# A change to a kernel

A Trainium2 kernel in raw Bass. Each change is traced through the code before it is run; then its result is given, and at the end why.

## The inputs

From the reference program:

~~~python
kernel_name = 'mk_seq_preln_d1_jaxref_r8_2d3d94'
_drawn_inputs = setup_inputs
def setup_inputs(seed: int=0):
    np.random.seed(seed)
    _w = jnp.asarray
    def _L0_attn_setup():
        import jax, jax.numpy as jnp
        import numpy as np
        N_HEADS = 16
        ROPE_BASE = 10000.0
        def _rope_tables(seq_len, d_head, dtype):
            inv_freq = 1.0 / ROPE_BASE ** (jnp.arange(0, d_head, 2, dtype=jnp.float32) / d_head)
            t = jnp.arange(seq_len, dtype=jnp.float32)
            freqs = t[:, None] * inv_freq[None, :]
            return (jnp.cos(freqs).astype(dtype), jnp.sin(freqs).astype(dtype))
        def _apply_rope(x, cos, sin):
            half = x.shape[-1] // 2
            x1, x2 = (x[..., :half], x[..., half:])
            return jnp.concatenate([x1 * cos - x2 * sin, x2 * cos + x1 * sin], axis=-1)
        key = jax.random.key(seed)
        k1, k2, k3 = jax.random.split(key, 3)
        d_model = 128
        x = jax.random.normal(k1, (2, 256, d_model), dtype=jnp.float32)
        w_qkv = jax.random.normal(k2, (d_model, 3 * d_model), dtype=jnp.float32) * d_model ** (-0.5)
        w_out = jax.random.normal(k3, (d_model, d_model), dtype=jnp.float32) * d_model ** (-0.5)
        return {'x': x, 'w_qkv': w_qkv, 'w_out': w_out}
    _L0_attn_in = _L0_attn_setup()
    def _L0_ffn_setup():
        import jax, jax.numpy as jnp
        import numpy as np
        B, S, D = (8, 512, 128)
        E, R, K = (6, 16, 2)
        key = jax.random.key(seed)
        ks = jax.random.split(key, 9)
        sc = 0.02
        return {'x': jax.random.normal(ks[0], (B, S, D), jnp.float32), 'base_W': jax.random.normal(ks[1], (D, D), jnp.float32) * sc, 'base_b': jax.random.normal(ks[2], (D,), jnp.float32) * sc, 'shared_A': jax.random.normal(ks[3], (R, D), jnp.float32) * sc, 'shared_B': jax.random.normal(ks[4], (D, R), jnp.float32) * sc, 'routed_A': jax.random.normal(ks[5], (E, R, D), jnp.float32) * sc, 'routed_B': jax.random.normal(ks[6], (E, D, R), jnp.float32) * sc, 'router_W': jax.random.normal(ks[7], (E, D), jnp.float32) * sc, 'router_b': jax.random.normal(ks[8], (E,), jnp.float32) * sc}
    _L0_ffn_in = _L0_ffn_setup()
    _d = {'L0_attn_x': _L0_attn_in['x'], 'L0_attn_w_qkv': _L0_attn_in['w_qkv'], 'L0_attn_w_out': _L0_attn_in['w_out'], 'L0_ffn_base_W': _L0_ffn_in['base_W'], 'L0_ffn_base_b': _L0_ffn_in['base_b'], 'L0_ffn_shared_A': _L0_ffn_in['shared_A'], 'L0_ffn_shared_B': _L0_ffn_in['shared_B'], 'L0_ffn_routed_A': _L0_ffn_in['routed_A'], 'L0_ffn_routed_B': _L0_ffn_in['routed_B'], 'L0_ffn_router_W': _L0_ffn_in['router_W'], 'L0_ffn_router_b': _L0_ffn_in['router_b']}
    _x0 = _d['L0_attn_x']
    _d['L0_attn_x'] = jax.random.normal(jax.random.fold_in(jax.random.key(seed), 1), (1, 2048, 128), dtype=_x0.dtype)
    del _x0
    return _d
def setup_inputs(seed=0):
    import zlib
    import numpy as np
    out = dict(_drawn_inputs(seed))
    spreads = {}
    factors = {'L0_ffn_base_b': 2.956,
     'L0_ffn_shared_A': 3.329,
     'L0_ffn_shared_B': 3.351,
     'L0_ffn_routed_A': 4.586,
     'L0_ffn_routed_B': 4.614,
     'L0_ffn_router_W': 5.675,
     'L0_ffn_router_b': 8.0}
    for name, (base, spread) in spreads.items():
        noise = np.random.default_rng([zlib.crc32(name.encode()), seed]).standard_normal(out[name].shape)
        drawn = base * np.exp(spread * noise) if base else spread * noise
        out[name] = jnp.asarray(drawn.astype(out[name].dtype))
    for name, factor in factors.items():
        out[name] = (out[name] * factor).astype(out[name].dtype)
    return out
~~~

## The kernel

This version passes the check below. Parts that the changes do not touch are left out, as marked.

~~~python
from contextlib import ExitStack
import concourse.bass as bass
import numpy as np
from concourse import mybir
F32 = mybir.dt.float32
BF16 = mybir.dt.bfloat16
I32 = mybir.dt.int32
ALU = mybir.AluOpType
ACT = mybir.ActivationFunctionType
AX = mybir.AxisListType
P = 128
S = 2048
D = 128
H = 16
DH = D // H
NP = H // 2
HALF = NP * DH // 2
CH = 512
NC = S // CH
HALF_CH = CH // 2
TC = CH // P
NT = S // P
GH = 4
NG = H // GH
SQ = 32
TQ = CH // SQ
E, R = 6, 16
RD = R + E * R
SCALE = DH ** -0.5
EPS = 1e-5
BOUND = 60.0
MASKED = -3.0e38
ONE_ONE = float(np.array([0x3F803F80], np.uint32).view(np.float32)[0])
SLOTS = ((0, 0), (0, 1), (1, 0), (1, 1), (0, 2), (2, 0))
SHIFT = len(SLOTS)
SHIFT_ROWS = 3
SPAN = DH
SIDE = P // 2
K_ORDER = sorted((part, slot) for slot, (part, _) in enumerate(SLOTS))
Q_ORDER = sorted((part, slot) for slot, (_, part) in enumerate(SLOTS))
FIRST_BY_SP = (("K", 0), ("K", 1), ("K", 2), ("Q", 0), ("K", 3), ("K", 4), ("Q", 5))
FIRST_BY_ACT = (("Q", 1), ("Q", 3), ("Q", 4))
FIRST_BY_POOL = (("Q", 2), ("K", 5))
ROOT = 0.375 ** 0.2
NS = 3
NPB = 8
LAG = 5
PREPS = ((0, 2), (2, 2), (4, 4), (8, 4), (12, 4))
PIECES = ((0, 2), (2, 2), (4, 4), (8, 4), (12, 2), (14, 2))
FINISHES = ((0, 4), (4, 4), (8, 4), (12, 2), (14, 2))
NPREP, NPIECE, NFINISH = len(PREPS), len(PIECES), len(FINISHES)
NEW_PREP = {next(i for i, (at, n) in enumerate(PIECES) if at + n > t0): p for p, (t0, _) in enumerate(PREPS)}
FINISH_OF = [next(f for f, (t0, n) in enumerate(FINISHES) if t0 <= at < t0 + n) for at, _ in PIECES]
SWAPPED_PREPS = 3
def group_work(t0, tiles):
    if tiles == 4:
        return ([[("full", kt, (0,)), ("full", kt, (1,))] for kt in range(t0 + 1)]
                + [[("ends", t0 + 1, (0,)), ("ends", t0 + 1, (1,))], [("mid", t0 + 2, (0, 1))]])
    wide = [("wide", kt, (0, 1)) for kt in range(t0 + 1)] + [("half", t0 + 1, (0, 1))]
    return [wide[n:n + 2] for n in range(0, len(wide), 2)]
def plan():
    units, blocks = [], []
    for i, (t0, tiles) in enumerate(PIECES):
        for g in range(NG):
            work = group_work(t0, tiles)
            for n, members in enumerate(work):
                mine = list(range(len(units), len(units) + len(members)))
                for kind, kt, pairs in members:
                    units.append(dict(i=i, g=g, kind=kind, kt=kt, pairs=pairs, diagonal=kt >= t0, block=len(blocks)))
                blocks.append(dict(i=i, g=g, units=mine, first=n == 0, last=n == len(work) - 1,
                                   diagonal=any(units[u]["diagonal"] for u in mine)))
    return units, blocks
UNITS, BLOCKS = plan()
MASKS_THROUGH = [sum(u["diagonal"] for u in UNITS[:n + 1]) for n in range(len(UNITS))]
FIRST_UNIT = [next(n for n, u in enumerate(UNITS) if u["i"] == i) for i in range(NPIECE)]
NEW_KEYS_UNIT = {next(n for n, u in enumerate(UNITS) if u["i"] == i and u["diagonal"]): p for i, p in NEW_PREP.items()}
def blocks_by_unit():
    due = {}
    for b, block in enumerate(BLOCKS):
        due.setdefault(block["units"][-1] + LAG, []).append(b)
    return due
def pieces(unit_kind):
    return {"full": [(0, 0, CH, 0)],
            "ends": [(0, P, CH - P, 0), (2, CH - P, P, CH - P)],
            "mid": [(0, 2 * P, 2 * P, 0)],
            "wide": [(0, 0, 2 * P, 0)],
            "half": [(0, P, P, 0)]}[unit_kind]
def pair_step(unit_kind):
    return P if unit_kind == "half" else 2 * P
# ... lines 90 to 101 left out
FIRST_KEPT = ("Q1", "Q2", "BD", "B", "K1", "K2")
SECOND = ("T", "Q", "QS", "K", "KS", "Q1", "Q2", "BD", "B", "K1", "K2", "V")
LATER = ("L1", "L2", "L3", "T", "Q", "K", "Q1", "Q2", "BD", "B", "K1", "K2", "V")
FINISH = ("A", "O", "M1", "M2", "M3", "X", "R", "W1", "W2", "U", "F")
PRODUCT_JOBS = ("T", "Q", "QS", "K", "KS", "B", "V", "O", "X", "R", "U", "F")
MAKES_INPUT = ("L3", "BD", "A", "M3", "W2")
WARM = {"O": 8, "X": 16, "R": 3, "U": 16, "F": 3}
WARM_START = 16
WARM_BOUND = 3
WARM_FLAG = 1
ORDER = (
    [(name, 1) for name in FIRST_KEPT],
    [(name, 2) for name in SECOND],
# ... lines 115 to 119 left out
PLACES = (
# ... lines 121 to 127 left out
def schedule():
    jobs, at = [], {}
    for i, (mine, places) in enumerate(zip(ORDER, PLACES)):
        assert len(mine) == len(places)
        for job, place in zip(mine, places):
            at.setdefault(FIRST_UNIT[i] + place, []).append(len(jobs))
            jobs.append(job)
    tail = list(range(len(jobs), len(jobs) + len(FINISH)))
    jobs += [(name, NFINISH - 1) for name in FINISH]
    return jobs, at, tail
JOBS, JOBS_AT, TAIL_JOBS = schedule()
IS_PRODUCT = [name in PRODUCT_JOBS for name, _ in JOBS]
FEEDS = {max([m for m in range(n) if IS_PRODUCT[m] or JOBS[m][0] in MAKES_INPUT], default=None)
         for n in range(len(JOBS)) if IS_PRODUCT[n]} - {None}
PRODUCTS = [sum(IS_PRODUCT[:n + 1]) for n in range(len(JOBS))]
FED = [len([m for m in FEEDS if m < n]) for n in range(len(JOBS))]
def build(nc, x, w_qkv, rope_c, rope_s, w_out, w_down, w_up, w_base, router_b, ident, head_sum,
          own_side, lower, future, out):
    x_t = x.rearrange("(n p) d -> p n d", p=P)
    out_t = out.rearrange("(n p) d -> p n d", p=P)
    with ExitStack() as ctx:
        def sb(name, shape, dt=F32):
            return ctx.enter_context(nc.sbuf_tensor(name, shape, dt))
        def sem(name):
            return ctx.enter_context(nc.semaphore(name))
        wqkv = sb("wqkv", [P, 5, D])
        wout = sb("wout", [P, D])
        wdown = sb("wdown", [P, RD + E])
        wup = sb("wup", [RD + 1, D])
        wbase = sb("wbase", [P, D])
        rbias = sb("rbias", [P, E])
        idf = sb("idf", [P, P])
        idb = sb("idb", [P, P], BF16)
        hsum = sb("hsum", [P, H])
        low = sb("low", [P, E, E])
# ... lines 163 to 166 left out
        xs = sb("xs", [P, NT, D])
        kst = sb("kst", [P, NP, S], BF16)
# ... lines 169 to 175 left out
        att = sb("att", [P, 2, TQ, NG, DH])
# ... lines 177 to 182 left out
        mv = sb("mv", [P, 2, TC, 2])
        var = sb("var", [P, 2, TC])
        rstd = sb("rstd", [P, 2, TC])
# ... lines 186 to 192 left out
        ln = sb("ln", [P, TC, D])
        feat = sb("feat", [P, CH])
        lowT = sb("lowT", [P, TC, D])
        low_rank = sb("low_rank", [P, TC, P])
        lg = sb("lg", [P, TC, E])
        small = sb("small", [P, TC])
        chosen = sb("chosen", [P, TC])
        gate = sb("gate", [P, TC, E])
        above = sb("above", [P, TC, E, E])
        ties = sb("ties", [P, TC, E, E])
        rank = sb("rank", [P, TC, E])
        rmax = sb("rmax", [P, TC, H])
        mparts = sb("mparts", [P, TC, 2, SHIFT_ROWS, NP])
        mrest = sb("mrest", [P, TC, H])
        mbf = sb("mbf", [P, TC, H], BF16)
        mrow = sb("mrow", [2 * SHIFT_ROWS * NP, CH], BF16)
        ps = ctx.enter_context(nc.psum_tensor("ps", [P, NS, 2, CH], F32))
        po = ctx.enter_context(nc.psum_tensor("po", [P, CH], F32))
        pm = ctx.enter_context(nc.psum_tensor("pm", [P, CH], F32))
        def bank(n):
            return ps[:, 1, 0, :] if n == TAIL_JOBS[-1] else pm[:, :]
        def first_bank(p, name):
            which = ("Q", "QS", "K", "KS").index(name)
            return ps[:, 2 * p, which // 2, (which % 2) * HALF_CH:(which % 2 + 1) * HALF_CH]
        x_in = [sem(f"x_in{c}") for c in range(NC)]
        rope_in = [sem(f"rope_in{c}") for c in range(NC)]
        ident_in, qkv_in, const_in, ffn_in = sem("ident_in"), sem("qkv_in"), sem("const_in"), sem("ffn_in")
# ... lines 220 to 244 left out
        job_full = sem("job_full")
        scores_ready = sem("scores_ready")
        exp_ready = sem("exp_ready")
        masked = sem("masked")
        block_done = sem("block_done")
        o_free = sem("o_free")
        logits_ready = sem("logits_ready")
        logits_exp = sem("logits_exp")
        y_ready = sem("y_ready")
        stored = sem("stored")
        max_masks = [sem(f"max_masks{p}") for p in range(NPREP)]
        max_scores = [sem(f"max_scores{p}") for p in range(NPREP)]
        max_taken = [sem(f"max_taken{p}") for p in range(NPREP)]
        max_vec = [sem(f"max_vec{p}") for p in range(NPREP)]
        max_rows = [sem(f"max_rows{p}") for p in range(NPREP)]
        max_stacked = [sem(f"max_stacked{p}") for p in range(NPREP)]
        block = ctx.enter_context(nc.Block())
        def columns(p):
            return slice(PREPS[p][0] * P, (PREPS[p][0] + PREPS[p][1]) * P)
        def local(p):
            at = PREPS[p][0] % TC * P
            return slice(at, at + PREPS[p][1] * P)
        def chunk(p):
            return PREPS[p][0] // TC
        def turned_bank(p):
            return (pm, po)[p][:, 0:HALF_CH]
        def at_flag(engine, p):
            engine.wait_ge(flag_ready, p + 1)
            return engine.value_load(flag[0:1, p:p + 1], min_val=0, max_val=1)
        def newton(engine, then, v, r, s):
            for _ in range(3):
                then(engine.tensor_tensor(s, r, r, ALU.mult))
                then(engine.tensor_tensor(s, s, v, ALU.mult))
                then(engine.tensor_scalar(s, s, -0.5, 1.5, ALU.mult, ALU.add))
                then(engine.tensor_tensor(r, r, s, ALU.mult))
# ... lines 280 to 287 left out
        def inverse_sqrt(engine, then, at, nt):
            v, r, s = var[:, at, 0:nt], rstd[:, at, 0:nt], sq[:, at, 0:nt]
            then(engine.tensor_scalar(v, mv[:, at, 0:nt, 1], EPS, None, ALU.add))
            then(engine.tensor_scalar(r.bitcast(I32), v.bitcast(I32), -0.5, float(0x5F3759DF), ALU.mult, ALU.add))
            if engine is nc.gpsimd:
                newton(engine, then, v, r, s)
            else:
                third_order(engine, then, v, r, s)
        def normal_row(engine, dst, at, t, tile):
            return engine.tensor_scalar(dst, xs[:, tile, :], mv[:, at, t, 0:1], rstd[:, at, t:t + 1],
                                        ALU.subtract, ALU.mult)
        def side(stacked, e):
            return stacked[e * SIDE:(e + 1) * SIDE]
        def key_slot(r, p):
            return kst[r:P:SPAN, :, columns(p)]
        def query_slot(r, p):
            return qst[r:P:SPAN, :, columns(p)]
        def wait_for_fill(engine, p):
            if chunk(p) < NC - 1:
                engine.wait_ge(filled, 2 * chunk(p) + 2)
            else:
                engine.wait_ge(filled_last, 2)
        def wait_for_keys(engine, p):
            if p == 0:
                by_pool = sum(which == "K" for which, _ in FIRST_BY_POOL)
                engine.wait_ge(keys_in[0], 16 * (len(SLOTS) - by_pool))
                engine.wait_ge(keys_by_pool, 16 * by_pool)
            else:
                engine.wait_ge(keys_in[p], 16 * len(SLOTS))
# ... lines 317 to 336 left out
        def _(sp):
            def load_chunk(c):
                cols = slice(c * CH, (c + 1) * CH)
                sp.dma_start(xs[:, c * TC:(c + 1) * TC, :], x_t[:, c * TC:(c + 1) * TC, :]).then_inc(x_in[c], 16)
                if c == 0:
                    sp.dma_start(idf[:, :], ident).then_inc(ident_in, 16)
                    sp.dma_start(wqkv[:, :, :], w_qkv).then_inc(qkv_in, 16)
                sp.dma_start(cosT[:, c % 2, :], rope_c[:, cols]).then_inc(rope_in[c], 16)
                sp.dma_start(sinT[:, c % 2, :], rope_s[:, cols]).then_inc(rope_in[c], 16)
            def stack(p):
                wait_for_fill(sp, p)
                for part, r in Q_ORDER:
                    sp.wait_ge(query_parts, 3 * p + part + 1)
                    sp.dma_start(query_slot(r, p), parts[:, 1, part, local(p)]).then_inc(queries_in[p], 16)
                for part, r in K_ORDER:
                    sp.wait_ge(key_parts, 3 * p + part + 1)
                    sp.dma_start(key_slot(r, p), parts[:, 0, part, local(p)]).then_inc(keys_in[p], 16)
            def stack_maxima(p):
                n = PREPS[p][1] * P
                with sp.If(at_flag(sp, p) > 0):
                    sp.wait_ge(max_rows[p], 1)
                    for e in range(2):
                        sp.dma_start(qst[e * SIDE + SHIFT:e * SIDE + SHIFT + SPAN * SHIFT_ROWS:SPAN, :, columns(p)],
                                     mrow[e * SHIFT_ROWS * NP:(e + 1) * SHIFT_ROWS * NP, 0:n]).then_inc(max_stacked[p], 16)
                    sp.wait_ge(max_stacked[p], 32)
            def store(f):
                t0, nt = FINISHES[f]
                sp.wait_ge(y_ready, f + 1)
                sp.dma_start(out_t[:, t0:t0 + nt, :], xs[:, t0:t0 + nt, :]).then_inc(stored, 16)
            load_chunk(0)
            load_chunk(1)
            for dst, src in ((own, own_side), (hsum, head_sum), (fut, future)):
                sp.dma_start(dst[:, :], src).then_inc(const_in, 16)
            sp.dma_start(low[:, :, :], lower).then_inc(const_in, 16)
            first_stack(sp, sp.dma_start, FIRST_BY_SP, keys_in[0], queries_in[0])
            stack_maxima(0)
            stack(1)
            stack_maxima(1)
            for dst, src in ((wout, w_out), (wdown, w_down), (wup, w_up), (wbase, w_base), (rbias, router_b)):
                sp.dma_start(dst[:, :], src).then_inc(ffn_in, 16)
            stack(2)
            load_chunk(2)
            stack_maxima(2)
            stack(3)
            load_chunk(3)
            stack_maxima(3)
            store(0)
            stack(4)
            stack_maxima(4)
            for f in range(1, NFINISH):
                store(f)
            sp.wait_ge(stored, 16 * NFINISH)
        @block.gpsimd
        def _(pool):
            nc.gpsimd.memset(va[:, :, :, DH:DH + 1], 1.0).then_inc(zeroed, 1)
            steps = [0]
            def then(ins):
                steps[0] += 1
                ins.then_inc(pool_steps, 1)
                pool.wait_ge(pool_steps, steps[0])
            pool.wait_ge(moments_ready, 1)
            inverse_sqrt(nc.gpsimd, then, 1, TC)
            first_stack(pool, nc.gpsimd.dma_start, FIRST_BY_POOL, keys_by_pool, queries_by_pool)
            for t in range(TC):
                normal_row(nc.gpsimd, xn[:, 1, t, :], 1, t, TC + t).then_inc(second_rows, 1)
            for u, unit in enumerate(UNITS):
                if not unit["diagonal"]:
                    continue
                pool.wait_ge(exp_ready, u + 1)
                buf = pbuf[:, u % NPB, :]
                if unit["kind"] in ("mid", "wide"):
                    edges = [buf.rearrange("p (h q) -> p h q", h=4)[:, :, 0:P]]
                elif unit["kind"] == "half":
                    edges = [buf[:, e * CH:e * CH + 2 * P].rearrange("p (h q) -> p h q", h=2) for e in range(2)]
                else:
                    heads = buf.rearrange("p (h q) -> p h q", h=2)
                    edges = [heads[:, :, place:place + P] for _, _, _, place in pieces(unit["kind"])]
                for edge in edges:
                    ins = nc.gpsimd.affine_select(out=edge, in_=edge, compare_op=ALU.is_ge, fill=0.0, base=0,
                                                  pattern=[[0, edge.shape[1]], [1, P]], channel_multiplier=-1)
                ins.then_inc(masked, 1)
        @block.scalar
        def _(act):
            def fill_keys(c):
                nc.scalar.copy(kst[:, :, c * CH:(c + 1) * CH].bitcast(F32),
                               fillers[:, 0:1].unsqueeze(2).broadcast_to([P, NP, CH // 2])).then_inc(filled, 1)
            def fill_queries(c):
                nc.scalar.copy(qst[:, :, c * CH:(c + 1) * CH].bitcast(F32),
                               fillers[:, 1:2].unsqueeze(2).broadcast_to([P, NP, CH // 2])).then_inc(filled, 1)
            def turn(p):
                act.wait_ge(first_turned, p + 1)
                nc.scalar.copy(xnT[:, 0, local(p)], turned_bank(p)).then_inc(first_input, 1)
            def take_v(p):
                t0, nt = PREPS[p]
                act.wait_ge(first_v_full, p + 1)
                nc.scalar.copy(va[:, t0:t0 + nt, :, 0:DH],
                               turned_bank(p).rearrange("p (t h d) -> p t h d", t=nt, h=H)).then_inc(v_ready, 1)
            act.wait_ge(ones_set, 2)
            fill_keys(0)
            fill_queries(0)
            fill_keys(1)
            turn(0)
            turn(1)
            fill_queries(1)
            act.wait_ge(roped, 1)
            nc.scalar.copy(parts[:, 0, 0, local(0)], rot[:, 0, local(0)]).then_inc(key_parts, 1)
            take_v(0)
            act.wait_ge(roped, 2)
            nc.scalar.copy(parts[:, 1, 0, local(0)], rot[:, 1, local(0)]).then_inc(query_parts, 1)
            act.wait_ge(left_over, 1)
            nc.scalar.copy(parts[:, 0, 1, local(0)], rest[:, 0, local(0)]).then_inc(key_parts, 1)
            act.wait_ge(left_over, 2)
            nc.scalar.copy(parts[:, 1, 1, local(0)], rest[:, 1, local(0)]).then_inc(query_parts, 1)
            first_stack(act, nc.scalar.dma_start, FIRST_BY_ACT, None, queries_by_act)
            take_v(1)
            fill_keys(2)
            for u, unit in enumerate(UNITS):
                act.wait_ge(scores_ready, u + 1)
                if u >= NPB:
                    act.wait_ge(block_done, UNITS[u - NPB]["block"] + 1)
                width = 2 * P if unit["kind"] == "half" else CH
                probs = pbuf[:, u % NPB, :].rearrange("p (b q) -> p b q", b=2)
                nc.scalar.activation(probs[:, :, 0:width], ps[:, u % NS, :, 0:width],
                                     ACT.Exp, scale=SCALE).then_inc(exp_ready, 1)
                if u + 1 == FIRST_UNIT[1]:
                    fill_queries(2)
                for n in JOBS_AT.get(u, ()):
                    if JOBS[n][0] == "R":
                        nt = FINISHES[JOBS[n][1]][1]
                        act.wait_ge(logits_ready, JOBS[n][1] + 1)
                        nc.scalar.activation(gate[:, 0:nt, :], lg[:, 0:nt, :], ACT.Exp).then_inc(logits_exp, 1)
            nt = FINISHES[-1][1]
            act.wait_ge(logits_ready, NFINISH)
            nc.scalar.activation(gate[:, 0:nt, :], lg[:, 0:nt, :], ACT.Exp).then_inc(logits_exp, 1)
        @block.vector
        def _(dve):
            steps = [0]
            def then(ins):
                steps[0] += 1
                ins.then_inc(vec, 1)
                dve.wait_ge(vec, steps[0])
            def spread(tile, at, nt, ready=None):
                for t in range(nt):
                    ins = nc.vector.bn_stats(stats[:, t, :], xs[:, tile + t, :])
                then(ins)
                for t in range(nt):
                    ins = nc.vector.bn_aggr(mv[:, at, t, :], stats[:, t, :])
                if ready is None:
                    then(ins)
                else:
                    ins.then_inc(ready, 1)
            def rows(tile, nt, dst):
                for t in range(nt):
                    ins = normal_row(nc.vector, dst[:, t, :], 0, t, tile + t)
                then(ins)
            def normalise(f, groups, blocks):
                heads = oq[:, groups, blocks, :]
                shape = [P, groups.stop - groups.start, blocks.stop - blocks.start, DH]
                then(nc.vector.reciprocal(rec[:, groups, blocks], heads[:, :, :, DH]))
                then(nc.vector.tensor_tensor(att[:, f % 2, blocks, groups, :].rearrange("p b g d -> p g b d"),
                                             heads[:, :, :, 0:DH],
                                             rec[:, groups, blocks].unsqueeze(3).broadcast_to(shape), ALU.mult))
            def evacuate(block_index):
                b = BLOCKS[block_index]
                i, g = b["i"], b["g"]
                f = FINISH_OF[i]
                tile, nt = PIECES[i]
                first = (tile - FINISHES[f][0]) * P // SQ
                mine = slice(first, first + nt * P // SQ)
                dve.wait_ge(block_done, block_index + 1)
                nc.vector.transpose(oq[:, g, mine, :].rearrange("p b r -> p (b r)"),
                                    po[:, 0:nt * P]).then_inc(o_free, 1)
                dve.wait_ge(o_free, i * NG + g + 1)
                if f == NFINISH - 1:
                    normalise(f, slice(g, g + 1), mine)
                elif g == NG - 1 and tile + nt == sum(FINISHES[f]):
                    normalise(f, slice(0, NG), slice(0, FINISHES[f][1] * P // SQ))
# ... lines 514 to 525 left out
            def add_up(which, p):
                cols = local(p)
                return nc.vector.tensor_tensor(rot[:, which, cols], rot[:, which, cols], rest[:, which, cols], ALU.add)
# ... lines 529 to 551 left out
            def set_flag(p, product):
                then(nc.vector.tensor_reduce(bmax[:, :], product[0:1, 0:H], AX.X, ALU.max))
                nc.vector.tensor_scalar(flag[0:1, p:p + 1], bmax[:, :], BOUND / SCALE, None, ALU.is_gt).then_inc(flag_ready, 1)
            def order_routes(nt):
                shape = [P, nt, E, E]
# ... lines 557 to 564 left out
                then(nc.vector.tensor_reduce(rank[:, 0:nt, :], over, AX.X, ALU.add))
            def choose(nt):
                mine, total, kept = gate[:, 0:nt, :], small[:, 0:nt], chosen[:, 0:nt]
                then(nc.vector.scalar_tensor_tensor(mine, rank[:, 0:nt, :], 1.5, mine, ALU.is_lt, ALU.mult))
                then(nc.vector.tensor_reduce(kept, mine, AX.X, ALU.add))
                then(nc.vector.scalar_tensor_tensor(total, total, 1e-6, kept, ALU.mult, ALU.add))
                then(nc.vector.reciprocal(total, total))
                then(nc.vector.tensor_tensor(mine, mine, total.unsqueeze(2).broadcast_to([P, nt, E]), ALU.mult))
            def take(n):
                name, c = JOBS[n]
                if name in PRODUCT_JOBS:
                    dve.wait_ge(job_full, PRODUCTS[n])
                product = bank(n)
                if name in FINISH:
                    t0, nt = FINISHES[c]
                    tiles = slice(t0, t0 + nt)
                    by_tile = product[:, 0:nt * P].rearrange("p (t d) -> p t d", t=nt)
                if name == "L1":
                    dve.wait_ge(x_in[chunk(c)], 16)
# ... lines 584 to 628 left out
                elif name == "R":
# ... lines 630 to 634 left out
                    nc.vector.tensor_tensor(mine, mine, top.unsqueeze(2).broadcast_to([P, nt, E]),
                                            ALU.subtract).then_inc(logits_ready, 1)
                    then(nc.vector.tensor_copy(low_rank[:, 0:nt, 0:RD], by_tile[:, :, 0:RD]))
                elif name == "W1":
                    dve.wait_ge(logits_exp, c + 1)
                    order_routes(nt)
                elif name == "W2":
# ... lines 642 to 647 left out
                                               product[0:RD + 1, 0:nt * P]))
                elif name == "F":
                    nc.vector.tensor_tensor(xs[:, tiles, :], by_tile, xs[:, tiles, :], ALU.add).then_inc(y_ready, 1)
                    dve.wait_ge(y_ready, c + 1)
                if n in FEEDS:
                    nc.vector.engine_nop().then_inc(job_fed, 1)
            def rope_second(name):
                which, count = (1, 6) if name == "Q" else (0, 8)
                dve.wait_ge(first_full, count)
                rope(which, 1, first_bank(1, name), first_bank(1, name + "S"))
                then(add_up(which, 1))
                nc.vector.engine_nop().then_inc(second_read, 1)
            def row_maxima(p):
                tile, nt = PREPS[p]
                width = nt * P
                with dve.If(at_flag(dve, p) > 0):
                    dve.wait_ge(ident_in, 16)
                    dve.wait_ge(const_in, 16 * 4)
                    nc.vector.tensor_copy(idb[:, :], idf[:, :]).then_inc(max_masks[p], 1)
                    nc.vector.tensor_copy(futb[:, :], fut[:, :]).then_inc(max_masks[p], 1)
                    wait_for_fill(dve, p)
                    wait_for_queries(dve, p)
                    for e in range(2):
                        nc.vector.tensor_scalar(qone[:, e, :, 0:width], qst[:, :, columns(p)], own[:, e:e + 1], None,
                                                ALU.mult).then_inc(max_masks[p], 1)
                    for t in range(nt):
                        keys = (tile + t + 1) * P
# ... lines 675 to 683 left out
                    def after(ins):
                        n[0] += 1
                        ins.then_inc(max_vec[p], 1)
                        dve.wait_ge(max_vec[p], n[0])
# ... lines 688 to 724 left out
            for which, ready in enumerate((key_parts, query_parts)):
                dve.wait_ge(left_over, which + 1)
                dve.wait_ge(ready, 2)
                nc.vector.tensor_tensor(parts[:, which, 2, cols], rest[:, which, cols], parts[:, which, 1, cols],
                                        ALU.subtract).then_inc(ready, 1)
            bound(0).then_inc(bound_ready, 1)
            rope_second("Q")
# ... lines 732 to 735 left out
            for u in range(len(UNITS)):
                if u in FIRST_UNIT and FIRST_UNIT.index(u) in NEW_PREP:
                    row_maxima(NEW_PREP[FIRST_UNIT.index(u)])
                    if NEW_PREP[FIRST_UNIT.index(u)] == 2:
                        last = slice((NC - 1) * CH, NC * CH)
                        nc.vector.memset(kst[:, :, last].bitcast(F32), ONE_ONE).then_inc(filled_last, 1)
                        nc.vector.memset(qst[:, :, last].bitcast(F32), 0.0).then_inc(filled_last, 1)
                for b in due.get(u, ()):
                    if BLOCKS[b]["last"]:
                        evacuate(b)
                for n in JOBS_AT.get(u, ()):
                    take(n)
            for u in range(len(UNITS), len(UNITS) + LAG):
                for b in due.get(u, ()):
                    if BLOCKS[b]["last"]:
                        evacuate(b)
            for n in TAIL_JOBS:
                take(n)
        @block.tensor
        def _(pe):
            def scores(u):
                unit = UNITS[u]
                i, g, kt = unit["i"], unit["g"], unit["kt"]
                if u >= NS:
                    pe.wait_ge(exp_ready, u - NS + 1)
                if u == 2:
                    pe.wait_ge(second_read, 2)
                for at, pair in enumerate(unit["pairs"]):
                    for dk, q0, n, place in pieces(unit["kind"]):
                        key = (kt + dk) * P
                        q = PIECES[i][0] * P + q0
                        place += at * pair_step(unit["kind"])
                        for e in range(2):
                            ins = nc.tensor.matmul(ps[:, u % NS, e, place:place + n],
                                                   side(kst, e)[:, g * 2 + pair, key:key + P],
                                                   side(qst, e)[:, g * 2 + pair, q:q + n], start=True, stop=True)
                ins.then_inc(scores_ready, 1)
            def values(b):
                blk = BLOCKS[b]
                last_unit = blk["units"][-1]
                i, g = blk["i"], blk["g"]
                if blk["diagonal"]:
                    pe.wait_ge(masked, MASKS_THROUGH[last_unit])
                    pe.wait_ge(v_ready, max(p for at, p in NEW_PREP.items() if at <= i) + 1)
                else:
                    pe.wait_ge(exp_ready, last_unit + 1)
                if blk["first"]:
                    group = i * NG + g
                    if group:
                        pe.wait_ge(o_free, group)
                terms = value_terms(blk)
                for m, (kt, q0, n, sources) in enumerate(terms):
                    for j, (u, at) in enumerate(sources):
                        ins = nc.tensor.matmul(po[32 * j:32 * j + DH + 1, q0:q0 + n],
                                               va[:, kt, g * GH + j, :], pbuf[:, u % NPB, at:at + n],
                                               start=blk["first"] and m == 0,
                                               stop=blk["last"] and m + 1 == len(terms), skip_group_check=True)
                ins.then_inc(block_done, 1)
            def base(product, nt):
                for t in range(nt):
                    nc.tensor.matmul(product[:, t * P:(t + 1) * P], feat[:, t * P:(t + 1) * P], wbase[:, :],
                                     start=t == 0, stop=False, skip_group_check=True)
            def project(p, name, product):
                which = ("K", "KS", "Q", "QS").index(name)
                return nc.tensor.matmul(product, wqkv[:, which, :], xnT[:, chunk(p) % 2, local(p)], start=True, stop=True)
            def project_v(p, product):
                at = local(p).start
                for t in range(PREPS[p][1]):
                    ins = nc.tensor.matmul(product[:, t * P:(t + 1) * P], xnT[:, chunk(p) % 2, at + t * P:at + (t + 1) * P],
                                           wqkv[:, 4, :], start=True, stop=True)
                return ins
            def sum_bound(product):
                return nc.tensor.matmul(product[0:1, 0:H], bnd[:, :], hsum[:, :], start=True, stop=True)
            def job(n):
                name, c = JOBS[n]
                if name not in PRODUCT_JOBS:
                    return
                pe.wait_ge(job_fed, FED[n])
                product = bank(n)
                tile = lambda t: slice(t * P, (t + 1) * P)
                nt = FINISHES[c][1] if name in FINISH else TC
                if name == "T":
                    if c == 2:
                        pe.wait_ge(second_rows, TC)
                    for t in range(TC):
                        ins = nc.tensor.transpose(product[:, tile(t)], xn[:, chunk(c) % 2, t, :], idf[:, :])
                elif name in ("K", "KS", "Q", "QS"):
                    ins = project(c, name, product)
                elif name == "V":
                    ins = project_v(c, product)
                elif name == "B":
                    ins = sum_bound(product)
                elif name == "O":
                    pe.wait_ge(ffn_in, 16 * 5)
                    for t in range(nt):
                        ins = nc.tensor.matmul(product[:, tile(t)], feat[:, tile(t)], wout[:, :], start=True, stop=True)
                elif name == "X":
                    for t in range(nt):
                        ins = nc.tensor.transpose(product[:, tile(t)], ln[:, t, :], idf[:, :])
                elif name == "R":
                    for t in range(nt):
                        ins = nc.tensor.matmul(product[:, t * P:t * P + RD + E], feat[:, tile(t)], wdown[:, :],
                                               start=True, stop=True)
                    if n in TAIL_JOBS:
                        ins.then_inc(job_full, 1)
                        base(bank(TAIL_JOBS[-1]), nt)
                        return
                elif name == "U":
                    for t in range(nt):
                        ins = nc.tensor.transpose(product[0:RD + 1, tile(t)], low_rank[:, t, 0:RD + 1], idf[:, :])
                elif name == "F":
                    if n not in TAIL_JOBS:
                        base(product, nt)
                    for t in range(nt):
                        ins = nc.tensor.matmul(product[:, tile(t)], lowT[0:RD + 1, t, :], wup[:, :], start=False, stop=True,
                                               skip_group_check=True)
                ins.then_inc(job_full, 1)
            def row_maxima(p):
                first, nt = PREPS[p]
# ... lines 855 to 887 left out
                    ins.then_inc(max_scores[p], 1)
                    pe.wait_ge(max_stacked[p], 32)
                pe.nop()
            def keep_warm(times, left, right):
                for _ in range(times):
                    nc.tensor.matmul(ps[:, 1, 1, :], left, right, start=True, stop=True)
            pe.wait_ge(warm_ready, 1)
            zeros = xnT[:, 0, :].bitcast(BF16)
            keep_warm(WARM_START, zeros[:, 0:P], zeros[:, 0:CH])
            pe.wait_ge(ident_in, 16)
            for t in range(TC):
                pe.wait_ge(first_rows, t + 1)
                ins = nc.tensor.transpose(turned_bank(t // 2)[:, t % 2 * P:(t % 2 + 1) * P], xn[:, 0, t, :], idf[:, :])
# ... lines 901 to 911 left out
            pe.wait_ge(bound_ready, 1)
            sum_bound(pm[:, :]).then_inc(bound_full, 1)
            keep_warm(WARM_FLAG, wqkv[:, 0, :], xnT[:, 0, :])
            pe.wait_ge(ones_set, 4)
# ... lines 916 to 927 left out
                    values(b)
                for n in JOBS_AT.get(u, ()):
                    job(n)
            for u in range(len(UNITS), len(UNITS) + LAG):
                for b in due.get(u, ()):
                    values(b)
            for n in TAIL_JOBS:
                keep_warm(WARM.get(JOBS[n][0], 0), kst[:, 0, 0:P], kst[:, 0, 0:CH])
                job(n)
def rope_tables(order):
    inv = (np.float32(1.0) / np.float32(10000.0) ** (np.arange(0, DH, 2, dtype=np.float32) / np.float32(DH))).astype(np.float32)
    angle = (np.arange(S, dtype=np.float32)[:, None] * inv[None, :]).astype(np.float32)
    half = DH // 2
    d = order % DH
    cos, sin = np.cos(angle), np.sin(angle)
    sign = np.where(d < half, -1.0, 1.0).astype(np.float32)
    return np.ascontiguousarray(cos[:, d % half].T), np.ascontiguousarray((sin[:, d % half] * sign).T)
def kernel(L0_attn_x, L0_attn_w_qkv, L0_attn_w_out, L0_ffn_base_W, L0_ffn_base_b, L0_ffn_shared_A,
# ... lines 946 to 979 left out
    args = {name: nc.dram_tensor(f"{name}_dram", a.shape, F32, kind="ExternalInput").ap() for name, a in arrays.items()}
    out = nc.dram_tensor("out_dram", (S, D), F32, kind="ExternalOutput").ap()
# ... lines 982 to 985 left out
~~~

## The check

Each version is built for the chip and then run in the instruction-level simulator with its race detector on. The run must end, and the outputs must be finite and agree with the reference within bounds. A version can fail by a data race, a semaphore race, a deadlock, NaN or inf, wrong values, a read of memory that it has not written, or a refusal by the build. The simulator fills memory that was never written with NaN and refuses most reads of bytes that still belong to an earlier tile. The race detector takes semaphore waits and drains, with what follows from them, as order. Queue order serves between TensorE's matmuls and transposes, except in the row-tile case below; on another engine it does not order a compute instruction's write after an earlier compute instruction's read, whatever the distance. It also counts as data races, when nothing orders them, two engines on one PSUM bank and 32-partition quadrant, reads included; two matmuls from different row tiles of one tiling mode into one bank and quadrant; and two Pool instructions in which different Q7 cores both read or both write the same 16 partitions, the cores being counted from each operand's start partition. A wait on an engine's compute instruction covers its earlier compute instructions. Most reads of SBUF or PSUM bytes last written under another tensor's name are refused, padding included.

## Change 1, to the kernel above

~~~diff
--- before.py
+++ after.py
@@ -51,18 +51,24 @@
 NPREP, NPIECE, NFINISH = len(PREPS), len(PIECES), len(FINISHES)
 NEW_PREP = {next(i for i, (at, n) in enumerate(PIECES) if at + n > t0): p for p, (t0, _) in enumerate(PREPS)}
 FINISH_OF = [next(f for f, (t0, n) in enumerate(FINISHES) if t0 <= at < t0 + n) for at, _ in PIECES]
+END, END_TILES = FINISHES[-1]
 SWAPPED_PREPS = 3
-def group_work(t0, tiles):
+def group_work(t0, tiles, last):
     if tiles == 4:
         return ([[("full", kt, (0,)), ("full", kt, (1,))] for kt in range(t0 + 1)]
                 + [[("ends", t0 + 1, (0,)), ("ends", t0 + 1, (1,))], [("mid", t0 + 2, (0, 1))]])
     wide = [("wide", kt, (0, 1)) for kt in range(t0 + 1)] + [("half", t0 + 1, (0, 1))]
+    if last:
+        wide = wide[-2:] + wide[:-2]
     return [wide[n:n + 2] for n in range(0, len(wide), 2)]
 def plan():
     units, blocks = [], []
     for i, (t0, tiles) in enumerate(PIECES):
         for g in range(NG):
-            work = group_work(t0, tiles)
+            end = (i, g) == (NPIECE - 1, NG - 1)
+            work = group_work(t0, tiles, end)
+            if end:
+                work[-1:] = [[unit] for unit in work[-1]]
             for n, members in enumerate(work):
                 mine = list(range(len(units), len(units) + len(members)))
                 for kind, kt, pairs in members:
@@ -105,7 +111,7 @@
 FINISH = ("A", "O", "M1", "M2", "M3", "X", "R", "W1", "W2", "U", "F")
 PRODUCT_JOBS = ("T", "Q", "QS", "K", "KS", "B", "V", "O", "X", "R", "U", "F")
 MAKES_INPUT = ("L3", "BD", "A", "M3", "W2")
-WARM = {"O": 8, "X": 16, "R": 3, "U": 16, "F": 3}
+WARM_O, WARM_X, WARM_R, WARM_U, WARM_F = 8, 7, 2, 14, 2
 WARM_START = 16
 WARM_BOUND = 3
 WARM_FLAG = 1
@@ -132,10 +138,8 @@
         for job, place in zip(mine, places):
             at.setdefault(FIRST_UNIT[i] + place, []).append(len(jobs))
             jobs.append(job)
-    tail = list(range(len(jobs), len(jobs) + len(FINISH)))
-    jobs += [(name, NFINISH - 1) for name in FINISH]
-    return jobs, at, tail
-JOBS, JOBS_AT, TAIL_JOBS = schedule()
+    return jobs, at
+JOBS, JOBS_AT = schedule()
 IS_PRODUCT = [name in PRODUCT_JOBS for name, _ in JOBS]
 FEEDS = {max([m for m in range(n) if IS_PRODUCT[m] or JOBS[m][0] in MAKES_INPUT], default=None)
          for n in range(len(JOBS)) if IS_PRODUCT[n]} - {None}
@@ -201,6 +205,7 @@
         above = sb("above", [P, TC, E, E])
         ties = sb("ties", [P, TC, E, E])
         rank = sb("rank", [P, TC, E])
+        end_over = sb("end_over", [P, END_TILES, E, E])
         rmax = sb("rmax", [P, TC, H])
         mparts = sb("mparts", [P, TC, 2, SHIFT_ROWS, NP])
         mrest = sb("mrest", [P, TC, H])
@@ -209,8 +214,6 @@
         ps = ctx.enter_context(nc.psum_tensor("ps", [P, NS, 2, CH], F32))
         po = ctx.enter_context(nc.psum_tensor("po", [P, CH], F32))
         pm = ctx.enter_context(nc.psum_tensor("pm", [P, CH], F32))
-        def bank(n):
-            return ps[:, 1, 0, :] if n == TAIL_JOBS[-1] else pm[:, :]
         def first_bank(p, name):
             which = ("Q", "QS", "K", "KS").index(name)
             return ps[:, 2 * p, which // 2, (which % 2) * HALF_CH:(which % 2 + 1) * HALF_CH]
@@ -251,6 +254,19 @@
         logits_ready = sem("logits_ready")
         logits_exp = sem("logits_exp")
         y_ready = sem("y_ready")
+        end_turned = sem("end_turned")
+        end_summed = sem("end_summed")
+        end_rows = sem("end_rows")
+        end_rows_turned = sem("end_rows_turned")
+        end_input = sem("end_input")
+        end_down = sem("end_down")
+        end_logits = sem("end_logits")
+        end_exp = sem("end_exp")
+        end_shared = sem("end_shared")
+        end_routed = sem("end_routed")
+        end_low_turned = sem("end_low_turned")
+        end_low = sem("end_low")
+        end_full = sem("end_full")
         stored = sem("stored")
         max_masks = [sem(f"max_masks{p}") for p in range(NPREP)]
         max_scores = [sem(f"max_scores{p}") for p in range(NPREP)]
@@ -383,9 +399,12 @@
             store(0)
             stack(4)
             stack_maxima(4)
-            for f in range(1, NFINISH):
+            for f in range(1, NFINISH - 1):
                 store(f)
-            sp.wait_ge(stored, 16 * NFINISH)
+            for t in range(END_TILES):
+                sp.wait_ge(y_ready, NFINISH + t)
+                sp.dma_start(out_t[:, END + t:END + t + 1, :], xs[:, END + t:END + t + 1, :]).then_inc(stored, 16)
+            sp.wait_ge(stored, 16 * (NFINISH - 1 + END_TILES))
         @block.gpsimd
         def _(pool):
             nc.gpsimd.memset(va[:, :, :, DH:DH + 1], 1.0).then_inc(zeroed, 1)
@@ -465,9 +484,13 @@
                         nt = FINISHES[JOBS[n][1]][1]
                         act.wait_ge(logits_ready, JOBS[n][1] + 1)
                         nc.scalar.activation(gate[:, 0:nt, :], lg[:, 0:nt, :], ACT.Exp).then_inc(logits_exp, 1)
-            nt = FINISHES[-1][1]
-            act.wait_ge(logits_ready, NFINISH)
-            nc.scalar.activation(gate[:, 0:nt, :], lg[:, 0:nt, :], ACT.Exp).then_inc(logits_exp, 1)
+            act.wait_ge(end_rows_turned, 1)
+            nc.scalar.copy(feat[:, 0:END_TILES * P], pm[:, 0:END_TILES * P]).then_inc(end_input, 1)
+            act.wait_ge(end_down, 1)
+            by_tile = pm[:, 0:END_TILES * P].rearrange("p (t d) -> p t d", t=END_TILES)
+            nc.scalar.copy(low_rank[:, 0:END_TILES, 0:R], by_tile[:, :, 0:R]).then_inc(end_shared, 1)
+            act.wait_ge(end_logits, 1)
+            nc.scalar.activation(gate[:, 0:END_TILES, :], above[:, 0:END_TILES, 0, :], ACT.Exp).then_inc(end_exp, 1)
         @block.vector
         def _(dve):
             steps = [0]
@@ -574,7 +597,7 @@
                 name, c = JOBS[n]
                 if name in PRODUCT_JOBS:
                     dve.wait_ge(job_full, PRODUCTS[n])
-                product = bank(n)
+                product = pm[:, :]
                 if name in FINISH:
                     t0, nt = FINISHES[c]
                     tiles = slice(t0, t0 + nt)
@@ -651,6 +674,55 @@
                     dve.wait_ge(y_ready, c + 1)
                 if n in FEEDS:
                     nc.vector.engine_nop().then_inc(job_fed, 1)
+            def end_of_chunk():
+                f, nt = NFINISH - 1, END_TILES
+                tiles, wide = slice(END, END + nt), nt * P
+                by_tile = pm[:, 0:wide].rearrange("p (t d) -> p t d", t=nt)
+                last = ps[:, 1, 0, 0:wide].rearrange("p (t d) -> p t d", t=nt)
+                scale = rstd[:, 0, :]
+                nc.vector.transpose(feat[:, 0:wide],
+                                    att[:, f % 2, 0:wide // SQ, :, :].rearrange("p b g d -> p (b g d)")).then_inc(end_turned, 1)
+                dve.wait_ge(end_summed, 1)
+                then(nc.vector.tensor_tensor(xs[:, tiles, :], by_tile, xs[:, tiles, :], ALU.add))
+                spread(END, 0, nt)
+                for t in range(nt):
+                    nc.vector.tensor_scalar(ln[:, t, :], xs[:, END + t, :], mv[:, 0, t, 0:1], None,
+                                            ALU.subtract).then_inc(end_rows, 1)
+                inverse_sqrt(nc.vector, then, 0, nt)
+                then(nc.vector.tensor_tensor(low_rank[:, 0:nt, RD], var[:, 0, 0:nt], scale[:, 0:nt], ALU.mult))
+                dve.wait_ge(ffn_in, 16 * 5)
+                dve.wait_ge(end_down, 1)
+                mine, top, less = lg[:, 0:nt, :], chosen[:, 0:nt], above[:, 0:nt, 0, :]
+                for t in range(nt):
+                    ins = nc.vector.scalar_tensor_tensor(lg[:, t, :], by_tile[:, t, RD:RD + E], scale[:, t:t + 1],
+                                                         rbias[:, :], ALU.mult, ALU.add)
+                then(ins)
+                then(nc.vector.tensor_reduce(top, mine, AX.X, ALU.max))
+                nc.vector.tensor_tensor(less, mine, top.unsqueeze(2).broadcast_to([P, nt, E]),
+                                        ALU.subtract).then_inc(end_logits, 1)
+                shape = [P, nt, E, E]
+                this, other = mine.unsqueeze(3).broadcast_to(shape), mine.unsqueeze(2).broadcast_to(shape)
+                tied, over = ties[:, 0:nt], end_over[:, 0:nt]
+                then(nc.vector.tensor_tensor(tied, other, this, ALU.is_equal))
+                nc.vector.tensor_tensor(over, other, this, ALU.is_gt)
+                then(nc.vector.tensor_tensor(tied, tied, low[:, :, :].unsqueeze(1).broadcast_to(shape), ALU.mult))
+                then(nc.vector.tensor_tensor(over, over, tied, ALU.add))
+                then(nc.vector.tensor_reduce(rank[:, 0:nt, :], over, AX.X, ALU.add))
+                dve.wait_ge(end_exp, 1)
+                nc.vector.tensor_reduce(small[:, 0:nt], gate[:, 0:nt, :], AX.X, ALU.add)
+                choose(nt)
+                dve.wait_ge(end_shared, 1)
+                nc.vector.tensor_tensor(low_rank[:, 0:nt, R:RD].rearrange("p t (e r) -> p t e r", e=E),
+                                        by_tile[:, :, R:RD].rearrange("p t (e r) -> p t e r", e=E),
+                                        gate[:, 0:nt, :].unsqueeze(3).broadcast_to([P, nt, E, R]),
+                                        ALU.mult).then_inc(end_routed, 1)
+                dve.wait_ge(end_low_turned, 1)
+                nc.vector.tensor_copy(lowT[0:RD + 1, 0:nt, :].rearrange("p t d -> p (t d)"),
+                                      pm[0:RD + 1, 0:wide]).then_inc(end_low, 1)
+                dve.wait_ge(end_full, 1)
+                for t in range(nt):
+                    nc.vector.scalar_tensor_tensor(xs[:, END + t, :], last[:, t, :], scale[:, t:t + 1], xs[:, END + t, :],
+                                                   ALU.mult, ALU.add).then_inc(y_ready, 1)
             def rope_second(name):
                 which, count = (1, 6) if name == "Q" else (0, 8)
                 dve.wait_ge(first_full, count)
@@ -749,8 +821,7 @@
                 for b in due.get(u, ()):
                     if BLOCKS[b]["last"]:
                         evacuate(b)
-            for n in TAIL_JOBS:
-                take(n)
+            end_of_chunk()
         @block.tensor
         def _(pe):
             def scores(u):
@@ -811,7 +882,7 @@
                 if name not in PRODUCT_JOBS:
                     return
                 pe.wait_ge(job_fed, FED[n])
-                product = bank(n)
+                product = pm[:, :]
                 tile = lambda t: slice(t * P, (t + 1) * P)
                 nt = FINISHES[c][1] if name in FINISH else TC
                 if name == "T":
@@ -836,16 +907,11 @@
                     for t in range(nt):
                         ins = nc.tensor.matmul(product[:, t * P:t * P + RD + E], feat[:, tile(t)], wdown[:, :],
                                                start=True, stop=True)
-                    if n in TAIL_JOBS:
-                        ins.then_inc(job_full, 1)
-                        base(bank(TAIL_JOBS[-1]), nt)
-                        return
                 elif name == "U":
                     for t in range(nt):
                         ins = nc.tensor.transpose(product[0:RD + 1, tile(t)], low_rank[:, t, 0:RD + 1], idf[:, :])
                 elif name == "F":
-                    if n not in TAIL_JOBS:
-                        base(product, nt)
+                    base(product, nt)
                     for t in range(nt):
                         ins = nc.tensor.matmul(product[:, tile(t)], lowT[0:RD + 1, t, :], wup[:, :], start=False, stop=True,
                                                skip_group_check=True)
@@ -891,6 +957,37 @@
             def keep_warm(times, left, right):
                 for _ in range(times):
                     nc.tensor.matmul(ps[:, 1, 1, :], left, right, start=True, stop=True)
+            def end_of_chunk():
+                hot = kst[:, 0, 0:P], kst[:, 0, 0:CH]
+                tile = lambda t: slice(t * P, (t + 1) * P)
+                keep_warm(WARM_O, *hot)
+                pe.wait_ge(end_turned, 1)
+                for t in range(END_TILES):
+                    ins = nc.tensor.matmul(pm[:, tile(t)], feat[:, tile(t)], wout[:, :], start=True, stop=True)
+                ins.then_inc(end_summed, 1)
+                keep_warm(WARM_X, *hot)
+                for t in range(END_TILES):
+                    pe.wait_ge(end_rows, t + 1)
+                    ins = nc.tensor.transpose(pm[:, tile(t)], ln[:, t, :], idf[:, :])
+                ins.then_inc(end_rows_turned, 1)
+                keep_warm(WARM_R, *hot)
+                pe.wait_ge(end_input, 1)
+                for t in range(END_TILES):
+                    ins = nc.tensor.matmul(pm[:, t * P:t * P + RD + E], feat[:, tile(t)], wdown[:, :], start=True, stop=True)
+                ins.then_inc(end_down, 1)
+                base(ps[:, 1, 0, :], END_TILES)
+                keep_warm(WARM_U, *hot)
+                pe.wait_ge(end_shared, 1)
+                pe.wait_ge(end_routed, 1)
+                for t in range(END_TILES):
+                    ins = nc.tensor.transpose(pm[0:RD + 1, tile(t)], low_rank[:, t, 0:RD + 1], idf[:, :])
+                ins.then_inc(end_low_turned, 1)
+                keep_warm(WARM_F, *hot)
+                pe.wait_ge(end_low, 1)
+                for t in range(END_TILES):
+                    ins = nc.tensor.matmul(ps[:, 1, 0, tile(t)], lowT[0:RD + 1, t, :], wup[:, :], start=False, stop=True,
+                                           skip_group_check=True)
+                ins.then_inc(end_full, 1)
             pe.wait_ge(warm_ready, 1)
             zeros = xnT[:, 0, :].bitcast(BF16)
             keep_warm(WARM_START, zeros[:, 0:P], zeros[:, 0:CH])
@@ -931,9 +1028,7 @@
             for u in range(len(UNITS), len(UNITS) + LAG):
                 for b in due.get(u, ()):
                     values(b)
-            for n in TAIL_JOBS:
-                keep_warm(WARM.get(JOBS[n][0], 0), kst[:, 0, 0:P], kst[:, 0, 0:CH])
-                job(n)
+            end_of_chunk()
 def rope_tables(order):
     inv = (np.float32(1.0) / np.float32(10000.0) ** (np.arange(0, DH, 2, dtype=np.float32) / np.float32(DH))).astype(np.float32)
     angle = (np.arange(S, dtype=np.float32)[:, None] * inv[None, :]).astype(np.float32)
~~~

### Trace

1. The hunks, in order.
- Plan: `END, END_TILES` = 14, 2. `group_work` gains `last`; the final group of the final piece is reordered and its last block is split in two.
- `WARM` becomes five constants. `schedule()` loses its tail jobs, which shrinks `JOBS`, `FEEDS`, `PRODUCTS` and `FED`.
- SBUF: new `end_over`, 2·6·6·4 = 288 bytes per partition. `bank` goes, and every job uses `pm`.
- Thirteen `end_*` semaphores are added.
- SP: the final store becomes one DMA per tile, on `y_ready` 5 and 6, with a `stored` total of 16·6.
- ACT tail: copies `pm` to `feat`, then `pm` to `low_rank[.., 0:R]`, then Exp of `above` into `gate`.
- DVE `end_of_chunk`: touches `att`, `feat`, `xs`, `stats`, `mv`, `ln`, `var`, `rstd`, `sq`, `low_rank`, `rbias`, `lg`, `chosen`, `above`, `ties`, `low`, `end_over`, `rank`, `small`, `gate`, `lowT`, and PSUM `pm` and `ps[:, 1, 0]`.
- PE: `job` loses its tail cases. `end_of_chunk` writes `pm`, `ps[:, 1, 0]` and, as warming, `ps[:, 1, 1]`.

2. Plan. Units per piece are 8, 16, 52, 84, 56 and 64, or 280 in total, unchanged. The last group has wide kt 0..14 plus half 15, 16 units. Reordered, it is wide14, half15, wide0 .. wide13. Pairs give 8 blocks, and `work[-1:] = [[unit] for unit in work[-1]]` makes 9. Does the first block mix diagonal and plain units? Both kt values are >= 14, so `masked` covers both. The start flag falls on a wide+half block, a shape that piece 0 already uses as its first block. `value_terms` is left out, so its treatment of a single wide unit is not visible; "mid" is already a single-unit block. The last block is due at 279 + 5 = 284, inside the drain range 280..284.

3. Reuse of `pbuf`. ACT waits on `UNITS[u - NPB]["block"] + 1`. For u = 279 that is unit 271, whose block is due on PE at 276 or earlier, while scores run up to 279 with NS = 3. Score unit 276 needs exp 273, which needs the block of unit 265, long done. No cycle.

4. Does warming race with Exp on slot 1? The last `values` takes the non-diagonal arm, `pe.wait_ge(exp_ready, last_unit + 1)`, which is 280, so every Exp has finished before `keep_warm(WARM_O, *hot)` writes `ps[:, 1, 1]`. `base(ps[:, 1, 0, :], ...)` is covered by the same wait.

5. Handover of `pm` into the tail. PE writes `pm` only after `end_turned`, set by the DVE transpose that follows all `take` calls on DVE. A wait on that instruction covers the earlier DVE reads of `pm` and writes of `feat`. Then `end_summed` (O), the DVE add, and `end_rows` before each transpose into `pm`: with t = 0 and 1 the waits are 1 and 2, and DVE supplies two increments in order. ACT reads `pm` after `end_rows_turned`. PE writes the down product after `end_input`. Each link orders PE's write after the previous reader.

6. Who reads `pm` after `end_down`? PE signals it on the last `wdown` matmul. ACT then runs:
`act.wait_ge(end_down, 1)` followed by `nc.scalar.copy(low_rank[:, 0:END_TILES, 0:R], by_tile[:, :, 0:R]).then_inc(end_shared, 1)`, with `by_tile` a view of `pm[:, 0:256]`.
DVE runs `dve.wait_ge(end_down, 1)` followed by, for t = 0 and 1, `nc.vector.scalar_tensor_tensor(lg[:, t, :], by_tile[:, t, RD:RD + E], ...)`, with its own `by_tile` also over `pm`.
`pm` is [P, 512] F32, exactly one 2 KiB bank, and both reads span all 128 partitions, hence all four quadrants. The columns differ (0:16 against 112:118 of each tile), but the bank does not.

7. Is there any order between those two reads? From ACT to DVE, the candidate is `dve.wait_ge(end_shared, 1)`, which stands after `choose(nt)`, well past the `lg` reads. `dve.wait_ge(end_exp, 1)` is also later than the `lg` reads. From DVE to ACT, the candidate is `act.wait_ge(end_logits, 1)`, which stands after the `low_rank` copy in ACT's stream. Earlier DVE signals reaching ACT through PE are `end_turned` and `end_rows`, both issued before the `lg` reads. `ffn_in` concerns SP's loads only. So both reads are released by the same increment and neither follows the other.

8. Does read against read count? The Trainium skill's PSUM page states that ScalarE and VectorE on one bank and quadrant at once collide, even when both read and whatever the columns, and that colliding readers mostly get wrong data. The check counts this as a data race, reads included. The suspicion holds.

9. The later DVE read of `pm`, the routed product, follows `dve.wait_ge(end_shared, 1)` and is ordered after ACT's copy. PE's next write of `pm` waits on `end_shared` and `end_routed`. The `lowT` copy waits on `end_low_turned`. Only the pair of step 6 is open.

10. Do ACT and DVE collide in `low_rank`? DVE writes column 112 while ACT writes columns 0..15, which are different bytes. DVE's `R:RD` write, columns 16..111, comes after. PE's transposes of finish 3 are behind `end_rows_turned` for ACT.

11. Same-engine hazards on DVE. `chosen` is read as `top` by the `less` subtraction and rewritten as `kept` in `choose`; the `then` on `tied` lies between and covers the subtraction. `over` lacks its own wait, but the next `then` covers it before it is read. `small` is written without a wait, and `choose`'s first `then` covers that.

12. Values. `ln` is centred only. The final `scale[:, t:t + 1]` multiplies base, low-rank and bias together; the bias column holds var·rstd, so scaling returns it to 1, provided that `third_order` (left out) keeps `v`. Logits are scaled before `rbias` is added. `ps[:, 1, 0]` opens with start at t = 0 and accumulates later, and no other start touches that bank in between.

13. Stores. `y_ready` is 4 after finishes 0..3 and becomes 5 and 6; SP waits for 5 and 6. The count 16·(4 + 2) = 96 matches six stores.

14. Weighing. No hang, illegal operand or unwritten read appears in the printed lines. The fault of steps 6 to 8 does not depend on an unseen line: two engines read bank `pm` with no order between them, on every schedule. It is expected that the race detector reports it before any value is compared.

Verdict before the run: it fails with a data race (chance of passing: 4 in 100).

### Result

The version failed with a data race.

~~~text
PsumBankConflict: PSUM bank conflict (core 0): DVE READ(pm) and the earlier Activation READ(pm) both use PSUM bank 7, partitions 0-31, and nothing orders them: the earlier instruction is Activation instruction #303 and engine DVE is only synchronized with Activation instructions through #302.
Prior Instruction I-1385 : ACT TensorCopy wait:S[end_down]>=1 out=[dt.float32@low_rank_set:[[512, 128], [128, 2], [1, 16]]] in=[dt.float32@pm_set:[[512, 128], [128, 2], [1, 16]]]  update:S[end_shared]++1
Current Instruction I-2953 : DVE TensorScalarPtr wait:S[end_down]>=1 out=[dt.float32@lg_set:[[24, 128], [1, 6]]] in=[dt.float32@pm_set+112:[[512, 128], [1, 6]], dt.float32@rstd_set:[[8, 128], [1, 1]], dt.float32@rbias_set:[[6, 128], [1, 6]]] op0=AluOpType.mult reverse0=False op1=AluOpType.add reverse1=False apply_transpose=False is_tensor_scalar_addr=False is_scalar_tensor_tensor=True is_tensor_tensor_scan=False negate_second_output=False 
~~~

## Why change 1 failed

Another version passed the same check. Against the failing version:

~~~diff
--- before.py
+++ after.py
@@ -486,11 +486,10 @@
                         nc.scalar.activation(gate[:, 0:nt, :], lg[:, 0:nt, :], ACT.Exp).then_inc(logits_exp, 1)
             act.wait_ge(end_rows_turned, 1)
             nc.scalar.copy(feat[:, 0:END_TILES * P], pm[:, 0:END_TILES * P]).then_inc(end_input, 1)
-            act.wait_ge(end_down, 1)
+            act.wait_ge(end_logits, 1)
+            nc.scalar.activation(gate[:, 0:END_TILES, :], above[:, 0:END_TILES, 0, :], ACT.Exp).then_inc(end_exp, 1)
             by_tile = pm[:, 0:END_TILES * P].rearrange("p (t d) -> p t d", t=END_TILES)
             nc.scalar.copy(low_rank[:, 0:END_TILES, 0:R], by_tile[:, :, 0:R]).then_inc(end_shared, 1)
-            act.wait_ge(end_logits, 1)
-            nc.scalar.activation(gate[:, 0:END_TILES, :], above[:, 0:END_TILES, 0, :], ACT.Exp).then_inc(end_exp, 1)
         @block.vector
         def _(dve):
             steps = [0]
@@ -709,8 +708,13 @@
                 then(nc.vector.tensor_tensor(over, over, tied, ALU.add))
                 then(nc.vector.tensor_reduce(rank[:, 0:nt, :], over, AX.X, ALU.add))
                 dve.wait_ge(end_exp, 1)
-                nc.vector.tensor_reduce(small[:, 0:nt], gate[:, 0:nt, :], AX.X, ALU.add)
-                choose(nt)
+                kept, total, share = rank[:, 0:nt, :], small[:, 0:nt], gate[:, 0:nt, :]
+                nc.vector.tensor_reduce(total, share, AX.X, ALU.add)
+                then(nc.vector.scalar_tensor_tensor(kept, kept, 1.5, share, ALU.is_lt, ALU.mult))
+                then(nc.vector.tensor_reduce(top, kept, AX.X, ALU.add))
+                then(nc.vector.scalar_tensor_tensor(total, total, 1e-6, top, ALU.mult, ALU.add))
+                then(nc.vector.reciprocal(total, total))
+                then(nc.vector.tensor_tensor(share, kept, total.unsqueeze(2).broadcast_to([P, nt, E]), ALU.mult))
                 dve.wait_ge(end_shared, 1)
                 nc.vector.tensor_tensor(low_rank[:, 0:nt, R:RD].rearrange("p t (e r) -> p t e r", e=E),
                                         by_tile[:, :, R:RD].rearrange("p t (e r) -> p t e r", e=E),
~~~

PE's `end_down` increment releases two engines at once. ACT runs `nc.scalar.copy(low_rank[:, 0:END_TILES, 0:R], by_tile[:, :, 0:R])`, which is I-1385. DVE runs `scalar_tensor_tensor(lg[:, t, :], by_tile[:, t, RD:RD + E], ...)`, which is I-2953; its offset `pm_set+112` is tile 0. Both read `pm`, bank 7, over 128 partitions. DVE first waits on ACT at `end_exp` or `end_shared`, both after these reads, and ACT waits for `end_logits` only after its copy.

The deciding rule stands in the check, the message and the Trainium skill's PSUM page: two engines on one bank and quadrant need an order, even for reads of different columns. In the kernel before the change, ACT's tail only ran Exp from `lg`; DVE alone read the tail's `pm` products.

Hunk 1 cures it. ACT's copy now follows `end_logits`, after both `lg` reads, and DVE's routed read still waits on `end_shared`.

A chip would be harmed when the reads overlap: that page reports error 1004 and mostly wrong data for colliding readers.

Hunk 2 removes another race, not run: `tensor_reduce(small, gate)` was followed, with no wait, by `choose` writing `gate` in place. The check does not let DVE queue order cover a write after a read. The repair writes `rank` instead.

The trace in hindsight. Steps 6 to 8 decided it: the pair, the missing order and the read-against-read rule are exactly what the message names. The counts hold on recount: 280 units, 9 blocks, 288 bytes, thirteen semaphores, 96 on `stored`.

Step 11 is incomplete. It covers the write of `small` but omits that the same reduce reads `gate`, which `choose`'s first instruction overwrites with no wait between. That second race was missed; the passing version lacks it.

Step 2 leaned on the left-out `value_terms` for the single wide block, and step 12 on `third_order`. The failing run settles neither; the passing version's diff does not touch either, so its pass supports both in the simulator.

To carry over. When work on one PSUM bank and quadrant is split between ScalarE and VectorE, check that one reader is ordered after the other, even for disjoint columns. When an in-place update follows a reduction of the same buffer on VectorE, look for a wait between the read and the write.
